# A change to a kernel

A Trainium2 kernel in raw Bass. Each change is traced through the code before it is run; then its result is given, and at the end why.

## The inputs

From the reference program:

~~~python
kernel_name = 'mk_seq_postln_d2_jaxref_r4_7f2bab'
~~~

The reference program's inputs, by name, type and shape:

~~~text
L0_attn_x: float32 [4, 1024, 256]
L0_attn_w_qkv: float32 [768, 256]
L0_attn_w_out: float32 [256, 256]
L0_ffn_W_r: float32 [256, 256]
L0_ffn_W_k: float32 [256, 256]
L0_ffn_W_v: float32 [256, 256]
L0_ffn_mu_r: float32 [256]
L0_ffn_mu_k: float32 [256]
L1_attn_Wq: float32 [256, 256]
L1_attn_bq: float32 [256]
L1_attn_Wk: float32 [256, 256]
L1_attn_bk: float32 [256]
L1_attn_Wv: float32 [256, 256]
L1_attn_bv: float32 [256]
L1_attn_Wo: float32 [256, 256]
L1_attn_bo: float32 [256]
L1_attn_random_features: float32 [16, 64]
L1_ffn_ln1_g: float32 [256]
L1_ffn_ln1_b: float32 [256]
L1_ffn_Wqkv: float32 [256, 768]
L1_ffn_Wproj: float32 [256, 256]
L1_ffn_ln2_g: float32 [256]
L1_ffn_ln2_b: float32 [256]
L1_ffn_Wgate: float32 [256, 8]
L1_ffn_W1: float32 [8, 256, 1024]
L1_ffn_b1: float32 [8, 1024]
L1_ffn_W2: float32 [8, 1024, 256]
L1_ffn_b2: float32 [8, 256]
~~~

## The kernel

This version passes the check below. Parts that the changes do not touch are left out, as marked.

~~~python
from collections import namedtuple
from contextlib import ExitStack
import numpy as np
import concourse.bass as bass
from concourse import mybir
ALU = mybir.AluOpType
ACT = mybir.ActivationFunctionType
AX = mybir.AxisListType
F32 = mybir.dt.float32
BF16 = mybir.dt.bfloat16
U32 = mybir.dt.uint32
P = 128
B, T, D = 4, 1024, 256
NT = T // P
NC = D // P
H, HD = 16, 16
HG = 4
NG = H // HG
WINDOW = 64
HALF = HD // 2
SCALE = HD ** -0.5
SLOTS = 6
KS = SLOTS * HD
KM = KS + 3
RING = 3
RING_COLUMNS = 1536
WQ = P + WINDOW
E_, F_, TOPK = 8, 1024, 2
N = B * T
CAP = 2 * N // E_
NF = F_ // P
CT = CAP // P
NEG = -2.0 ** 100
EPS = 1e-5
EARLY = 1
BANK = 512
DROPPED = 65536.0
def named(things):
    return namedtuple("Named", list(things))(*things.values())
def semaphores(nc, ctx, prefix, names):
    made = {n: ctx.enter_context(nc.semaphore(f"{prefix}_{n}")) for n in names.split()}
    return named(dict(made, all=[h for n, h in made.items() if not n.endswith("_gathered")]))
def dve_chain(dve, sem):
    count = [0]
    def link(ins):
        count[0] += 1
        ins.then_inc(sem, 1)
        dve.wait_ge(sem, count[0])
    return link
Step = namedtuple("Step", "engine cost after")
class Planner:
    LATE = {"PE": 0.2, "DVE": 0.14, "ACT": 0.14, "POOL": 0.1}
    LANDING = {"load": 4.5, "spread": 2.2, "source": 4.0, "x3_in": 3.0, "x3_out": 3.0, "x4_out": 3.0, "z_out": 3.0}
    def takes(self, x):
        return x[0] in self.TAKEN_BY and (x[0] != "values" or x[-1] == 0)
    def left_by(self, x):
        return (self.TAKEN_BY[x[0]],) + (x[1:-1] if x[0] == "values" else x[1:])
    def begin(self):
        self.steps, self.kinds = {}, {}
    def add(self, x, engine, cost, *after):
        mine = self.kinds.setdefault(x[0], [])
        self.steps[x] = Step(engine, cost, [y for y in after if y is not None] + mine[-1:])
        mine.append(x)
    def arrange(self):
        steps = self.steps
        order = {x: n for k in self.kinds.values() for n, x in enumerate(k)}
        followers = {x: [] for x in steps}
        for x, st in steps.items():
            for y in st.after:
                followers[y].append(x)
        waiting = {x: len(followers[x]) for x in steps}
        urgent, ends = {}, [x for x in steps if not followers[x]]
        while ends:
            x = ends.pop()
            st = steps[x]
            urgent[x] = st.cost + max([urgent[y] + (0.0 if steps[y].engine == st.engine else self.LANDING[x[0]]
                                                    if st.engine == "SP" else self.LATE[st.engine])
                                       for y in followers[x]], default=self.AHEAD.get((x[0], x[-1]), 0.0))
            for y in st.after:
                waiting[y] -= 1
                if not waiting[y]:
                    ends.append(y)
        queues = {}
        for kind, xs in self.kinds.items():
            queues.setdefault(steps[xs[0]].engine, []).append([list(reversed(xs))])
        free_at, done, banks, bank_free = {}, {}, {}, {b: 0.0 for b in self.BANKS}
        self.program = {e: [] for e in ("PE", "DVE", "ACT", "POOL", "SP")}
        self.bank, self.after, used = {}, {}, {}
        issue_of = {self.left_by(x): x for k in self.TAKEN_BY for x in self.kinds.get(k, []) if self.takes(x)}
        now, left = 0.0, len(steps)
        while left:
            soonest, moved = None, False
            for engine, lists in queues.items():
                at = free_at.get(engine, 0.0)
                best = None
                for (q,) in lists:
                    if not q:
                        continue
                    x = q[-1]
                    if any(y not in done for y in steps[x].after):
                        continue
                    ready = max([done[y] + (0.0 if steps[y].engine == engine else self.LANDING[y[0]] if steps[y].engine == "SP"
                                            else self.LATE[steps[y].engine]) for y in steps[x].after], default=0.0)
                    if self.takes(x):
                        b = min(bank_free, key=lambda k: bank_free[k])
                        ready = max(ready, bank_free[b])
                    start = max(at, ready)
                    if start > now:
                        soonest = start if soonest is None else min(soonest, start)
                    elif best is None or urgent[x] > urgent[best[0]]:
                        best = (x, q)
                if best is not None:
                    x, q = best
                    q.pop()
                    left -= 1
                    moved = True
                    end = now + steps[x].cost
                    free_at[engine] = done[x] = end
                    self.program[engine].append(x)
                    if self.takes(x):
                        b = min(bank_free, key=lambda k: bank_free[k])
                        self.bank[x], self.after[x] = b, used.get(b)
                        used[b] = x
                        bank_free[b] = float("inf")
                    if x in issue_of:
                        bank_free[self.bank[issue_of[x]]] = end + self.LATE[engine]
            if not moved:
                assert soonest is not None
                now = soonest
        self.order = order
        self.length = max(done.values())
SIGNAL = {}
for name, kinds in (("rows_turned", "oc_turn z_turn o_turn x1_turn x2_turn h_turn"),
                    ("rows_taken", "oc_take z_take o_take x1_take x2_take h_take"),
                    ("multiplied", "oc_pj pj r k0 v0 k1 v1 q1 out1"), ("rows_added", "oc_y y1 y3"),
                    ("measured", "z_var n1_var n2_var n3_var"), ("rooted", "z_root n1_root n2_root n3_root"),
                    ("scaled", "z_scale n1_scale n2_scale n3_scale"), ("act_applied", "z_act x1_act x2_act h_act x3_act"),
                    ("dve_applied", "z_dve x1_dve x2_dve h_dve x3_dve"), ("shifted", "dx mix_r mix_k"),
                    ("gate_done", "r_abs r_exp r_ln r_gate"), ("routed", "top index gates place"),
                    ("small_products", "logits position kv m a"), ("small_taken", "m_take a_take gexp"),
                    ("biased", "k1_sum v1_sum"), ("features", "k_feat q_feat")):
    SIGNAL.update({kind: name for kind in kinds.split()})
SINGLE = "x4 relu square r_low gated y2 stats2 residual k1_exp q_exp q_low kv_mask scatter x3_in x3_out x4_out z_out".split()
LAYER_KINDS = set(SIGNAL) | set(SINGLE)
LAYER_SEMS = " ".join(sorted(set(SIGNAL.values()) | set(SINGLE))) + " dve_link act_link"
class Plan(Planner):
    BANKS = tuple(range(8))
    TAKEN_BY = {"proj": "store", "fetch": "refill", "max": "reduce", "rows": "lines", "exp": "power", "out": "divide", "turn": "rest", "values": "collect",
                "back": "keep",
                "oc_turn": "oc_take", "oc_pj": "oc_y", "z_turn": "z_take", "logits": "top", "position": "place",
                "o_turn": "o_take", "pj": "y1", "x1_turn": "x1_take", "r": "r_low", "k0": "relu", "v0": "gated",
                "x2_turn": "x2_take", "k1": "k_feat", "v1": "v1_sum", "q1": "q_feat", "kv": "kv_mask", "m": "m_take",
                "a": "a_take", "out1": "y3", "h_turn": "h_take"}
    def __init__(self, order):
        self.batch, self.windowed = [b for b, w in order], [w for b, w in order]
        self.groups = len(order)
        self.units = [(g, h) for g in range(self.groups) for h in range(2)]
        self.of_kind = {x: [g for g in range(self.groups) if order[g] == x] for x in dict.fromkeys(order)}
        self.AHEAD = {}
        self.begin()
        self.describe()
        for b in range(B):
            self.describe_layer(b)
# ... lines 164 to 167 left out
    def place_of(self, g):
        return self.of_kind[self.batch[g], self.windowed[g]].index(g)
    def group_of(self, b, windowed, place):
        return self.of_kind[b, windowed][place]
    def projected(self, b, windowed):
        return NT * (self.group_of(b, windowed, NG - 1) // 2 + 1)
    def last_projected(self, b, windowed):
        return ("proj", self.group_of(b, windowed, NG - 1) // 2, NT - 1)
    def xa_left(self, b):
        return ("out1", 3, b - 1) if b == EARLY else self.last_projected(b, True)
    def count_shared(self):
        for xs in self.program.values():
            told = {}
            for x in xs:
                if x[0] in LAYER_KINDS:
                    name = SIGNAL.get(x[0], x[0])
                    self.order[x] = told.get(name, 0)
                    told[name] = self.order[x] + 1
    def query_cells(self, g, h):
        w = self.windowed[g]
        return [(t, max(P * t, BANK * h), min(BANK * (h + 1), P * t + WQ if w else T))
                for t in range(NT) if max(P * t, BANK * h) < min(BANK * (h + 1), P * t + WQ if w else T)]
    def key_spans(self, g, t):
        if self.windowed[g]:
            return [(max(0, P * t - WINDOW), P * t + P)]
        e = P * t + P
        return [(0, e)] if e <= BANK else [(0, BANK), (BANK, e)]
    def pieces(self, g, a, e):
        n = 2 if self.windowed[g] else 4 if e - a <= P else 2 if e - a <= 2 * P else 1
        return [(tuple(range(k, k + n)), a, e) for k in range(0, HG, n)]
    def final_values(self, g, h):
        return ("values",) + self.batch_of[g, h, self.query_cells(g, h)[-1][0]]
    def place_cells(self):
        self.batches, self.batch_of, self.column, self.freed_by = {}, {}, {}, {}
        at, held = 0, []
        for g, h in self.units:
            cells = self.query_cells(g, h)
            sizes = (3, 2) if len(cells) == 5 else (2,) * (len(cells) // 2)
            ends = [sum(sizes[:n + 1]) for n in range(len(sizes))]
            for n, end in enumerate(ends):
                self.batches[g, h, n] = cells[end - sizes[n]:end]
                for t, a, e in self.batches[g, h, n]:
                    if at + e - a > RING_COLUMNS:
                        at = 0
                    over = [x for x, y, z in held if y < at + e - a and z > at]
                    held = [x for x in held if x[0] not in over]
                    self.column[g, h, t], self.batch_of[g, h, t] = at, (g, h, n)
                    self.freed_by[g, h, t] = self.batch_of[over[-1]] if over else None
                    held.append(((g, h, t), at, at + e - a))
                    at += e - a
    def describe(self):
        groups, windowed, add = self.groups, self.windowed, self.add
        units = self.units
        def before(u, n):
            i = units.index(u) - n
            return units[i] if i >= 0 else None
        def name(kind, *at):
            x = (kind,) + at
            return x if x in self.steps else None
        turned, i = [], 0
# ... lines 228 to 234 left out
        def prep(j):
            b = self.batch[2 * j]
            rows = (("refill", 1, NC - 1, b) if b else None) if windowed[2 * j] else ("h_take", 1, NC - 1, b)
            for t in range(NT):
# ... lines 239 to 245 left out
                if t % 2:
# ... lines 247 to 253 left out
                    add(("low", j, q), "POOL", 1.2, ("mid", j, q))
                if j == 0 and t % 4 == 3:
                    load(0, t // 4)
            for g in (2 * j, 2 * j + 1):
                if g:
                    load(g)
        def load(g, y=None):
            last = ("power",) + self.last_piece(g - RING, 1) if g >= RING else None
            q = 3 if y is None else 2 * y + 1
            for part, kind in enumerate(("high", "mid", "low")):
                for a in range(2):
                    for slot in SLOTS_OF[a][part]:
                        add(("load", g, a, slot, y), "SP", 0.55 if y is not None else 1.05, (kind, g // 2, q), last)
        def unit(g, h):
# ... lines 268 to 278 left out
            last = name("reduce", g, 4 * h + 3, self.pieces(g, *self.key_spans(g, 4 * h + 3)[-1])[-1])
            if h and not windowed[g]:
                add(("least", g, h), "DVE", 0.1, last)
                last = ("least", g, h)
# ... lines 283 to 287 left out
        def softmax(g, h):
# ... lines 289 to 307 left out
            add(("out", g, h), "PE", 0.435, ("collect", g, h),
                *([] if self.place_of(g) else [self.known("x4_out", self.batch[g] - 2)] if windowed[g] else
                  [("o_turn", 1, EARLY), ("back", self.group_of(EARLY, True, 0), 1)] if not self.batch[g] else
                  [self.known(*x, self.batch[g] - 1) for x in (("z_out",), ("z_turn", 1, 1), ("x4", 3))]))
            add(("divide", g, h), "DVE", 0.7, ("out", g, h))
# ... lines 313 to 325 left out
    def known(self, *x):
        return x if 0 <= x[-1] < B else None
    def describe_norm(self, b, name, after, applied):
        for h in range(2):
            self.add((name + "_var", h, b), "DVE", 0.65, (after, 2 * h + 1, b))
            self.add((name + "_root", h, b), "ACT", 0.4, (name + "_var", h, b))
            self.add((name + "_scale", h, b), "DVE", 1.1, (name + "_root", h, b))
            for out in applied:
                for t in range(4 * h, 4 * h + 2):
                    read = ((("x3_act", t, b), ("x3_dve", t + 2, b)) if out == "h" else
                            (("x4", 2 * h + 1, b),) * 2 if out == "z" else (None, None))
                    self.add((out + "_act", t, b), "ACT", 0.51, (name + "_scale", h, b), read[0])
                    self.add((out + "_dve", t + 2, b), "DVE", 0.35, (name + "_scale", h, b), read[1])
    def describe_route(self, b):
        add = self.add
# ... lines 341 to 369 left out
    def describe_layer(self, b):
        def add(x, engine, cost, *after, other=()):
            self.add(x + (b,), engine, cost, *[y + (b,) if y and y[0] in LAYER_KINDS else y for y in after], *other)
        near = [self.group_of(b, True, p) for p in range(NG)]
# ... lines 374 to 439 left out
        for h in range(2):
            for c in range(NC):
                before = self.last_projected(b - 1, False) if b else self.last_projected(EARLY, True)
                add(("h_turn", h, c), "PE", 0.435, ("h_act", 4 * h + 1), ("h_dve", 4 * h + 3), before)
                add(("h_take", h, c), "ACT", 0.7, ("h_turn", h, c), before)
    def edges(self, cell, a, e):
        g, h, t = cell
        ahead = (a, min(e, P * t + P), True)
        behind = (max(a, P * t + WINDOW), e, False)
        return [x for x in ((ahead, behind) if self.windowed[g] else (ahead,)) if x[0] < x[1]]
    def last_piece(self, g, h):
        t, a, e = self.query_cells(g, h)[-1]
        return (g, h, t, self.pieces(g, a, e)[-1])
    def wait_bank(self, pe, x, s):
        y = self.after[x]
        if y is not None and y[0] not in LAYER_KINDS:
            x = self.left_by(y)
            pe.wait_ge({"proj": s.pj_read, "fetch": s.fetched, "max": s.max_read, "rows": s.rows_read, "turn": s.rest_done, "values": s.o_read, "exp": s.exp_done,
                        "out": s.out_read, "back": s.back_read}[y[0]], self.order[x] + 1)
        elif y is not None:
            self.done(pe, s, *self.left_by(y))
    def done(self, eng, s, *x):
        eng.wait_ge(s._asdict()[SIGNAL.get(x[0], x[0])], self.order[x] + 1)
SLOTS_OF = (((0, 1, 2), (3, 4), (5,)), ((0, 3, 5), (1, 4), (2,)))
def attend_and_pass_on(nc, u, s, x_dram, later, early_in, slots_gathered, slots_dram, z_dram, x4_dram):
    plan = Plan(ORDER)
    groups, order, windowed = plan.groups, plan.order, plan.windowed
    loaded = [h for n, h in s._asdict().items() if n.startswith("load")]
    rows_sent = (s.m_rows0, s.m_rows1)
    def o_of(g):
        return u.o if windowed[g] and plan.batch[g] != EARLY else u.y
    def in_bank(x, heads, w):
        n = len(heads)
        return u.psum[:, plan.bank[x], :].rearrange("p (h w) -> p h w", h=n)[:, :, 0:w]
    def rows_bank(x):
        return u.psum[:, plan.bank[x], :].bitcast(BF16)[:, 0:BANK]
    def split_of(q, part):
        return u.split[:, :, part, 2 * P * q:2 * P * q + 2 * P]
    def sums_of(g, h):
        return u.psum[:, plan.bank["values", g, h, 0], :]
    def turned_bank(j, q):
        return u.psum[:, plan.bank["turn", j, q], :].rearrange("p (a x) -> p a x", a=2)
    def probs_of(cell, a, e, y=None, z=None):
        at = plan.column[cell]
        return u.probs[:, :, at + (y or a) - a:at + (z or e) - a]
    def last_reduce(g, h):
        return ("reduce", g, 4 * h + 3, plan.pieces(g, *plan.key_spans(g, 4 * h + 3)[-1])[-1])
    def unit_number(g, h):
        return 2 * g + h
    def load_done(eng, g, y=None):
        if g:
            eng.wait_ge(loaded[g % RING], 16 * 2 * SLOTS * (g // RING + (g % RING > 0)))
        else:
            for n in range(2) if y is None else (y,):
                eng.wait_ge(loaded[RING + n], 16 * 2 * SLOTS)
    def done(eng, b, *x):
        plan.done(eng, s, *x, b)
    def bank_of(*x):
        return u.psum[:, plan.bank[x], :]
    def bank_pair(*x):
        return bank_of(*x).rearrange("p (t d) -> p t d", t=2)
    def half(h):
        return slice(BANK * h, BANK * h + BANK)
    def four(h):
        return slice(4 * h, 4 * h + 4)
    def product(pe, out, lhs, rhs, k):
        for t in range(2):
            for c in range(NC):
                ins = pe.matmul(out[:, D * t:D * t + D], lhs[:, c, P * (2 * k + t):P * (2 * k + t + 1)], rhs[:, c, :],
                                start=(c == 0), stop=(c == NC - 1))
        return ins
    def turned(pe, out, src, h, c):
        for t in range(4):
            ins = pe.transpose(out[:, P * t:P * t + P], src[:, 4 * h + t, P * c:P * c + P], u.id32[:, :])
        return ins
    def by_features(pe, out, weights, x, h, c):
        for a in range(NC):
            ins = pe.matmul(out, weights[:, a, P * c:P * c + P], x[:, a, half(h)], start=(a == 0), stop=(a == NC - 1))
        return ins
# ... lines 519 to 522 left out
    def norm_step(x):
        return x[0].split("_")[0], x[1]
    def both(name):
        return 2 if name == "n3" else 1
    sem = s._asdict()
    xa = u.xa[:, :, 1:T + 1]
    with nc.Block() as block:
        @block.sync
        def _(sp):
            for x in plan.program["SP"]:
# ... lines 533 to 537 left out
                elif kind == "load":
                    _, g, a, slot, y = x
                    part = [slot in slots for slots in SLOTS_OF[a]].index(True)
                    sp.wait_ge((s.high_done, s.mid_done, s.low_done)[part], 4 * (g // 2) + (4 if y is None else 2 * y + 2))
                    if g >= RING:
                        sp.wait_ge(s.exp_done, order[("power",) + plan.last_piece(g - RING, 1)] + 1)
                    cols = slice(0, T) if y is None else slice(BANK * y, BANK * y + BANK)
                    sp.dma_start(u.qk[g % RING][HD * slot:HD * slot + HD, HG * a:HG * a + HG, cols],
                                 u.split[HG * HD * (g % 2):HG * HD * (g % 2 + 1), a, part, cols]
                                 ).then_inc(loaded[g % RING if g else RING + y], 16)
                elif kind == "spread":
                    _, g, h = x
                    n = unit_number(g, h)
                    sp.wait_ge(s.rows_read, n + 1)
                    sp.dma_start(u.qk[g % RING][KS:KS + 3, 0:HG, BANK * h:BANK * h + BANK], u.mrow[n % 2][0:3 * HG, :]
                                 ).then_inc(rows_sent[n % 2], 16)
                elif kind == "x3_in":
                    sp.wait_ge(s.x3_out, 16 * (b + 1))
                    if b + 1 < B:
                        done(sp, b + 1, "out1", 3)
                    if b:
                        sp.wait_ge(s.x4_out, 16 * b)
                        sp.wait_ge(s.z_out, 16 * b)
                    sp.dma_start(u.o[:, :, :], x4_dram[T * b:T * b + T, :].rearrange("(t p) d -> p t d", p=P)
                                 ).then_inc(s.x3_in, 16)
                elif kind == "x3_out":
                    done(sp, b, "x3_act", 5)
                    done(sp, b, "x3_dve", 7)
                    sp.dma_start(x4_dram[T * b:T * b + T, :].rearrange("(t p) d -> p t d", p=P), u.x3[:, :, :]
                                 ).then_inc(s.x3_out, 16)
                elif kind == "x4_out":
                    done(sp, b, "x4", 3)
                    sp.dma_start(x4_dram[T * b:T * b + T, :].rearrange("(t p) d -> p t d", p=P), u.o[:, :, :]
                                 ).then_inc(s.x4_out, 16)
                else:
                    done(sp, b, "z_act", 5)
                    done(sp, b, "z_dve", 7)
                    sp.dma_start(z_dram[T * b:T * b + T, :].rearrange("(t p) d -> p t d", p=P), u.y[:, :, :]
                                 ).then_inc(s.z_out, 16)
            for n in range(2):
                sp.wait_ge(rows_sent[n], 16 * groups)
            for out in s.x3_out, s.x4_out, s.z_out:
                sp.wait_ge(out, 16 * B)
        @block.tensor
        def _(pe):
            for x in plan.program["PE"]:
                kind = x[0]
                if x in plan.bank:
                    plan.wait_bank(pe, x, s)
                if kind in LAYER_KINDS:
                    out = bank_of(*x)
                    x, b = x[:-1], x[-1]
                    if kind == "oc_turn":
                        pe.wait_ge(s.out_read, order[("divide", plan.group_of(b, False, 2 * x[2] + 1), x[1])] + 1)
                        ins = turned(pe, out, u.y, *x[1:])
                    elif kind == "oc_pj":
                        done(pe, b, "oc_take", x[1] // 2, 1)
                        ins = product(pe, out, u.xtr, u.wproj, x[1])
                    elif kind == "z_turn":
                        done(pe, b, "z_act", 4 * x[1] + 1)
                        done(pe, b, "z_dve", 4 * x[1] + 3)
                        ins = turned(pe, out, u.y, *x[1:])
                    elif kind == "logits":
                        done(pe, b, "z_take", 1, 1)
                        for t in range(NT):
                            for c in range(NC):
                                ins = pe.matmul(out[:, E_ * t:E_ * t + E_], u.xtr[:, c, P * t:P * t + P], u.wgate[:, c, :],
                                                start=(c == 0), stop=(c == NC - 1))
                    elif kind == "position":
                        done(pe, b, "index")
                        for t in range(NT):
                            part = out[:, E_ * t:E_ * t + E_]
                            pe.matmul(part, u.upto[:, :], u.chosen[:, t, :], start=True, stop=False)
                            for a in range(t):
                                pe.matmul(part, u.ones16[:, :], u.chosen[:, a, :], start=False, stop=False)
                            ins = pe.matmul(part, u.ones16[:, :], u.before[:, :], start=False, stop=True)
                    elif kind == "o_turn":
                        pe.wait_ge(s.out_read, order[("divide", plan.group_of(b, True, NG - 1), x[1])] + 1)
                        ins = turned(pe, out, u.y if b == EARLY else u.o, x[1], 1)
                    elif kind == "pj":
                        done(pe, b, "o_take", x[1] // 2)
                        pe.wait_ge(s.back_read, order[("keep", plan.group_of(b, True, 0), x[1] // 2)] + 1)
                        if b == 0 and x[1] == 0:
                            pe.wait_ge(later, 16 * len(LATER_WEIGHTS))
                        ins = product(pe, out, xa, u.wout, x[1])
                    elif kind == "x1_turn":
                        done(pe, b, "x1_act", 4 * x[1] + 1)
                        done(pe, b, "x1_dve", 4 * x[1] + 3)
                        ins = turned(pe, out, u.src, *x[1:])
                    elif kind == "r":
                        done(pe, b, "mix_r", x[1] // 2)
                        ins = product(pe, out, u.dx, u.wr, x[1] % 2)
                    elif kind == "k0":
                        done(pe, b, "mix_k", x[1])
                        ins = by_features(pe, out, u.wk0, u.xk, 0, x[2])
# ... lines 633 to 656 left out
                    elif kind == "m":
                        done(pe, b, "kv_mask")
                        for c in range(NC):
                            ins = pe.matmul(out[:, P * c:P * c + P], u.kvm[:, c, :], u.bg[:, :], start=True, stop=True)
                    elif kind == "a":
                        done(pe, b, "m_take")
                        for c in range(NC):
                            ins = pe.matmul(out[:, D * c:D * c + D], u.mt[:, c, :], u.wo1[:, c, :], start=True, stop=True)
                    elif kind == "out1":
                        done(pe, b, "a_take")
                        done(pe, b, "q_feat", x[1] // 2, 1)
                        ins = product(pe, out, xa, u.am, x[1])
                    elif kind == "h_turn":
                        done(pe, b, "h_act", 4 * x[1] + 1)
                        done(pe, b, "h_dve", 4 * x[1] + 3)
                        ins = turned(pe, out, u.src, *x[1:])
                    ins.then_inc(sem[SIGNAL.get(kind, kind)], 1)
                    continue
                g = x[1]
                n = order[x]
                q = u.qk[g % RING]
                if kind == "proj":
# ... lines 679 to 681 left out
                    b = plan.batch[2 * g]
                    if t == 0 and not first:
                        if not near:
                            done(pe, b, "h_take", 1, NC - 1)
                        elif b:
                            pe.wait_ge(s.fetched, 4 * b)
                    x_rows = u.xa[:, :, 1:T + 1] if near and b != EARLY else u.xt
                    for c in range(NC):
                        ins = pe.matmul(u.psum[:, plan.bank[x], 0:384].rearrange("p (a g y) -> p a g y", a=3, g=2),
                                        x_rows[:, c, P * t:P * t + P],
                                        (u.wqkv0 if near else u.wqkv1)[:, c, first:first + 2, :]
                                        .rearrange("p g (a y) -> p a g y", a=3), start=(c == 0), stop=(c == NC - 1))
                    ins.then_inc(s.pj_ready, 1)
                elif kind == "fetch":
# ... lines 696 to 700 left out
                    for t in range(4):
                        ins = pe.transpose(u.psum[:, plan.bank[x], P * t:P * t + P],
                                           (u.y if b == EARLY else u.src)[:, 4 * y + t, P * c:P * c + P], u.id32[:, :])
                    ins.then_inc(s.turned_back, 1)
# ... lines 705 to 710 left out
                elif kind == "max":
# ... lines 712 to 715 left out
                    if windowed[g]:
                        pe.matmul(out, u.id16[:, :], u.mask_q[:, :, WQ - (e - a):WQ], start=True, stop=True,
                                  skip_group_check=True)
                    elif last:
                        pe.matmul(out[:, :, P * t - a:P * t - a + P], u.id16[:, :],
                                  u.causal_q[:, :].unsqueeze(1).broadcast_to([P, len(heads), P]), start=True, stop=True,
                                  skip_group_check=True)
                    for i, h in enumerate(heads):
                        ins = pe.matmul(out[:, i, :], q[0:KS, h, P * t:P * t + P], q[0:KS, HG + h, a:e],
                                        start=not last, stop=True, skip_group_check=True)
                    ins.then_inc(s.max_ready, 1)
                elif kind == "rows":
                    pe.wait_ge(s.m_parts, n + 1)
                    for t in range(4):
                        ins = pe.transpose(rows_bank(x)[:, P * t:P * t + P], u.mparts[n % 2][:, 3 * HG * t:3 * HG * t + P], u.id16[:, :])
                    ins.then_inc(s.rows_ready, 1)
                elif kind == "exp":
# ... lines 733 to 735 left out
                    for i, h in enumerate(heads):
                        ins = pe.matmul(out[:, i, :], q[0:KM, HG + h, P * t:P * t + P], q[0:KM, h, a:e],
                                        start=True, stop=True, skip_group_check=True)
                    ins.then_inc(s.exp_ready, 1)
                elif kind == "values":
# ... lines 741 to 743 left out
                    for t, a, e in plan.batches[x[1:]]:
# ... lines 745 to 749 left out
                        for h in range(HG):
                            ins = pe.matmul(sums_of(g, h2)[32 * h:32 * h + 32, a - BANK * h2:e - BANK * h2], u.v[:, g % 4, t, (HD + 1) * h:(HD + 1) * h + 32],
                                            probs_of(cell, a, e)[:, h, :], start=(t == t0), stop=True,
                                            tile_position=(0, 32 * h), skip_group_check=True)
                    ins.then_inc(s.pv_done, 1)
                elif kind == "out":
                    h2 = x[2]
                    pe.wait_ge(s.o_read, n + 1)
                    for t in range(4):
                        ins = pe.transpose(u.psum[:, plan.bank[x], P * t:P * t + P],
                                           u.ot_sb[:, BANK * h2 + P * t:BANK * h2 + P * t + P], u.id32[:, :])
                    ins.then_inc(s.out_ready, 1)
                elif kind == "back":
                    y = x[2]
                    pe.wait_ge(s.out_read, order[("divide", g + 1, y)] + 1)
                    for t in range(4):
                        ins = pe.transpose(u.psum[:, plan.bank[x], P * t:P * t + P], o_of(g)[:, 4 * y + t, 0:P], u.id32[:, :])
                    ins.then_inc(s.back_ready, 1)
        @block.scalar
        def _(act):
            link = dve_chain(act, s.act_link)
            def take(b, x, turn, out, gain=None, offset=None):
                _, h, c = x
                done(act, b, turn, h, c)
                if gain is None:
                    return act.activation(out, bank_of(turn, h, c, b), ACT.Copy)
                return act.activation(out, bank_of(turn, h, c, b), ACT.Identity, scale=gain[:, c:c + 1], bias=offset[:, c:c + 1])
            for x in plan.program["ACT"]:
                kind = x[0]
                if kind in LAYER_KINDS:
# ... lines 780 to 788 left out
                    elif kind == "o_take":
# ... lines 790 to 792 left out
                        else:
                            act.wait_ge(s.pj_ready, plan.projected(b, True))
                        ins = act.activation(xa[:, 1, half(x[1])], bank_of("o_turn", x[1], b), ACT.Copy)
                    elif kind == "x1_take":
# ... lines 797 to 800 left out
                    elif kind == "h_take":
                        act.wait_ge(s.pj_ready, plan.projected(b - 1, False) if b else plan.projected(EARLY, True))
                        ins = take(b, x, "h_turn", u.xt[:, x[2], half(x[1])], u.ln1g, u.ln1b)
                    elif kind.endswith("_root"):
# ... lines 805 to 848 left out
                    elif kind == "a_take":
                        done(act, b, "a")
                        ins = act.activation(u.am[:, :, :].rearrange("p c x -> p (c x)"), bank_of("a", b), ACT.Copy)
                    ins.then_inc(sem[SIGNAL.get(kind, kind)], 1)
                    continue
                g = x[1]
# ... lines 855 to 894 left out
                elif kind == "keep":
# ... lines 896 to 899 left out
                    else:
                        act.wait_ge(s.pj_ready, plan.projected(plan.batch[g], True))
                    act.activation(xa[:, 0, BANK * y:BANK * y + BANK], u.psum[:, plan.bank[("back",) + x[1:]], :], ACT.Copy
                                   ).then_inc(s.back_read, 1)
# ... lines 904 to 911 left out
        def _(dve):
            chained = dve_chain(dve, s.dve_link)
            def sum_and_stats(b, x, product_kind, base, out, w):
                k = x[1]
                done(dve, b, product_kind, k)
                chained(dve.tensor_tensor(pair(out, k), bank_of(product_kind, k, b), pair(base, k), ALU.add))
                for t in (2 * k, 2 * k + 1):
                    ins = dve.bn_stats(w.bn[:, t, :], out[:, t, :])
                return ins
            for x in plan.program["DVE"]:
                kind = x[0]
                if kind in LAYER_KINDS:
# ... lines 924 to 1058 left out
                    elif kind == "place":
# ... lines 1060 to 1080 left out
                        ins = dve.tensor_tensor(u.before[:, :], u.before[:, :], u.count[:, :], ALU.add)
                    ins.then_inc(sem[SIGNAL.get(kind, kind)], 1)
                    continue
                g = x[1]
# ... lines 1085 to 1114 left out
                elif kind == "divide":
# ... lines 1116 to 1118 left out
                    if not windowed[g] and not plan.place_of(g) and not b:
                        done(dve, EARLY, "o_turn", 1)
                        dve.wait_ge(s.back_ready, order[("back", plan.group_of(EARLY, True, 0), 1)] + 1)
                    if not windowed[g] and not plan.place_of(g) and b:
                        dve.wait_ge(s.z_out, 16 * b)
# ... lines 1124 to 1137 left out
        def _(pool):
# ... lines 1139 to 1156 left out
            for x in plan.program["POOL"]:
                kind = x[0]
                if kind in LAYER_KINDS:
# ... lines 1160 to 1185 left out
                    elif kind == "q_low":
                        _, h, c = x
                        done(pool, b, "q_exp", h, c)
                        ins = pool.tensor_scalar(xa[:, c, half(h)], xa[:, c, half(h)], 1.0, None, ALU.min)
                    ins.then_inc(sem[SIGNAL.get(kind, kind)], 1)
                    continue
                n = order[x]
# ... lines 1193 to 1223 left out
ORDER = tuple([(0, True)] * NG + [x for b in range(B - 1) for x in [(b + 1, True)] * NG + [(b, False)] * NG] +
              [(B - 1, False)] * NG)
ROUND_SEMS = (LAYER_SEMS + " back_ready pj_ready pj_read product_done added turned high_done rest_done mid_done low_done "
            "src_in turned_back fetched back_read rows_ready rows_read max_ready max_read least_done m_parts m_rows0 m_rows1 "
            "exp_ready exp_done cleared pv_done o_read out_ready out_read chain " + " ".join(f"load{n}_in" for n in range(RING + 2)))
def constants():
# ... lines 1230 to 1232 left out
    def by_tile(x):
        return np.tile(x.reshape(NT, P, HD).transpose(1, 0, 2), HG).astype(np.float32)
# ... lines 1235 to 1237 left out
    return {
# ... lines 1239 to 1245 left out
        "c_next_token": (P * np.arange(NT)[None] + p).astype(np.uint32),
        "c_empty": np.repeat(np.stack([N + np.arange(P), 0 * np.arange(P)], 1).reshape(1, 2 * P), E_ * CT, 0).astype(np.uint32),
        "c_spare_rows": np.zeros((P, D), np.float32),
    }
def sbuf(nc, ctx, made, name, shape, dtype=F32):
    made[name] = ctx.enter_context(nc.sbuf_tensor(f"b_{name}", shape, dtype))
def attention_buffers(nc, ctx, u):
    sbuf(nc, ctx, u, "cossin", [P, 2, NT, HG * HD])
    sbuf(nc, ctx, u, "id16", [P, P], BF16)
    sbuf(nc, ctx, u, "mask_q", [P, 2, WQ], BF16)
    sbuf(nc, ctx, u, "causal_q", [P, P], BF16)
# ... lines 1257 to 1275 left out
def turn_tiles(pe, src, u, s, chunks=range(NC), half_ready=None):
    for h in range(2):
        if half_ready is not None:
            pe.wait_ge(half_ready, h + 1)
        for c in chunks:
            for t in range(4):
                ins = pe.transpose(u.psum[:, 2 * c + h, P * t:P * t + P], src[:, 4 * h + t, P * c:P * c + P], u.id32[:, :])
            ins.then_inc(s.turned, 1)
def take_turned(act, dst, u, s, before, gain=None, offset=None, chunks=range(NC)):
    for h in range(2):
        for n, c in enumerate(chunks):
            act.wait_ge(s.turned, before + len(chunks) * h + n + 1)
            d = dst[:, c, BANK * h:BANK * h + BANK]
            if gain is None:
                act.activation(d, u.psum[:, 2 * c + h, :], ACT.Copy).then_inc(s.taken, 1)
            else:
                act.activation(d, u.psum[:, 2 * c + h, :], ACT.Identity, scale=gain[:, c:c + 1],
                               bias=offset[:, c:c + 1]).then_inc(s.taken, 1)
def pair(x, k):
    return x[:, 2 * k:2 * k + 2, :].rearrange("p t d -> p (t d)")
def scatter_slots(pool, u, slots_dram, gathered):
    for k in range(TOPK):
        for t in range(NT):
            pool.indirect_dma_start(
                out=slots_dram, out_offset=bass.IndirectOffsetOnAxis(ap=u.write_at[:, k, t:t + 1], axis=0),
                in_=u.entry[:, k, t, :], in_offset=None, bounds_check=E_ * CAP - 1, oob_is_err=False
            ).then_inc(gathered, 16)
MOE_SEMS = ("consts_in w0_in w1_in rows_in floats entries_turned entries_taken x0_gathered x1_gathered turned taken "
            "h_ready h_done y_ready y_added y_done summed")
def load_expert(sp, e, u, s, w1_dram, w2_dram):
    sem = (s.w0_in, s.w1_in)[e % 2]
    sp.dma_start(u.w1[e % 2][:, :, :], w1_dram[e:e + 1, :, :].rearrange("o (c p) f -> p (o c) f", p=P)).then_inc(sem, 16)
    sp.dma_start(u.w2[e % 2][:, :, :], w2_dram[e:e + 1, :, :].rearrange("o (n p) d -> p (o n) d", p=P)).then_inc(sem, 16)
def gather_tokens(pool, e, u, s, z_dram):
    for t in range(CT):
        pool.indirect_dma_start(
            out=u.xg[e % 2][:, t, :], out_offset=None, in_=z_dram,
            in_offset=bass.IndirectOffsetOnAxis(ap=u.ids[:, CT * e + t:CT * e + t + 1], axis=0),
            bounds_check=N + P - 1, oob_is_err=True).then_inc((s.x0_gathered, s.x1_gathered)[e % 2], 16)
def experts(nc, u, s, slots_gathered, slots_dram, z_dram, w1_dram, b1_dram, w2_dram, b2_dram, x4_dram):
    weights_in = (s.w0_in, s.w1_in)
    gathered = (s.x0_gathered, s.x1_gathered)
    with nc.Block() as block:
        @block.sync
        def _(sp):
            sp.dma_start(u.b1[:, :], b1_dram).then_inc(s.consts_in, 16)
            sp.dma_start(u.b2b[:, :, :].rearrange("p e d -> p (e d)"),
                         b2_dram.rearrange("e d -> (e d)").unsqueeze(0).partition_broadcast(P)
                         .rearrange("p o d -> p (o d)")).then_inc(s.consts_in, 16)
            load_expert(sp, 0, u, s, w1_dram, w2_dram)
            sp.wait_ge(slots_gathered, 16 * TOPK * NT * B)
            sp.dma_start(u.slot_rows[:, :, :], slots_dram.rearrange("(r p) o -> r p o", p=P)).then_inc(s.rows_in, 16)
            load_expert(sp, 1, u, s, w1_dram, w2_dram)
            for e in range(2, E_):
                sp.wait_ge(s.y_ready, 4 * (e - 1))
                load_expert(sp, e, u, s, w1_dram, w2_dram)
        @block.gpsimd
        def _(pool):
            scatter_slots(pool, u, slots_dram, slots_gathered)
            pool.wait_ge(s.entries_taken, 2)
            gather_tokens(pool, 0, u, s, z_dram)
            gather_tokens(pool, 1, u, s, z_dram)
            for e in range(E_):
                for q in range(4):
                    pool.wait_ge(s.y_done, 4 * e + q + 1)
                    for t in range(2):
                        column = CT * e + 2 * q + t
                        if column:
                            pool.wait_ge(s.summed, 16 * column)
                        pool.indirect_dma_start(
                            out=x4_dram, out_offset=bass.IndirectOffsetOnAxis(ap=u.ids[:, column:column + 1], axis=0),
                            in_=u.ye[q][:, t, :], in_offset=None, bounds_check=N + P - 1, oob_is_err=True,
                            compute_op=ALU.add).then_inc(s.summed, 16)
                    if q == 0 and e + 2 < E_:
                        pool.wait_ge(s.turned, 4 * (e + 1))
                        gather_tokens(pool, e + 2, u, s, z_dram)
            pool.wait_ge(s.summed, 16 * E_ * CT)
        @block.tensor
        def _(pe):
            def turn(e):
                pe.wait_ge(gathered[e % 2], 16 * CT * (e // 2 + 1))
                for h in range(2):
                    for c in range(NC):
                        for t in range(4):
                            ins = pe.transpose(u.psum[:, 4 + 2 * c + h, P * t:P * t + P],
                                               u.xg[e % 2][:, 4 * h + t, P * c:P * c + P], u.id32[:, :])
                        ins.then_inc(s.turned, 1)
            pe.wait_ge(s.floats, 2)
            for x in range(2):
                pe.transpose(u.psum[:, x, 0:E_ * CT], u.slot_floats[:, x, :], u.id32[0:E_ * CT, 0:E_ * CT]
                             ).then_inc(s.entries_turned, 1)
            turn(0)
            for e in range(E_):
                pe.wait_ge(weights_in[e % 2], 32 * (e // 2 + 1))
                for n in range(NF):
                    for h in range(2):
                        k = 2 * n + h
                        if n == 0:
                            pe.wait_ge(s.taken, 4 * e + 2 * h + 2)
                        if k >= 4:
                            pe.wait_ge(s.h_done, 16 * e + k - 3)
                        elif e:
                            pe.wait_ge(s.y_added, 4 * (e - 1) + k + 1)
                        for c in range(NC):
                            ins = pe.matmul(u.psum[:, k % 4, :], u.w1[e % 2][:, c, P * n:P * n + P],
                                            u.xgt[:, c, BANK * h:BANK * h + BANK], start=(c == 0), stop=(c == NC - 1))
                        ins.then_inc(s.h_ready, 1)
                if e + 1 < E_:
                    turn(e + 1)
                pe.wait_ge(s.h_done, 16 * (e + 1))
                for q in range(4):
                    for t in range(2):
                        for n in range(NF):
                            ins = pe.matmul(u.psum[:, q, D * t:D * t + D],
                                            u.hid[:, n, P * (2 * q + t):P * (2 * q + t + 1)], u.w2[e % 2][:, n, :],
                                            start=(n == 0), stop=(n == NF - 1))
                    ins.then_inc(s.y_ready, 1)
        @block.scalar
        def _(act):
            def take(e):
                for h in range(2):
                    for c in range(NC):
                        act.wait_ge(s.turned, 4 * e + 2 * h + c + 1)
                        act.activation(u.xgt[:, c, BANK * h:BANK * h + BANK], u.psum[:, 4 + 2 * c + h, :], ACT.Identity,
                                       scale=u.ln2g[:, c:c + 1], bias=u.ln2b[:, c:c + 1]).then_inc(s.taken, 1)
            act.wait_ge(s.consts_in, 32)
            take(0)
            for e in range(E_):
                if e:
                    act.wait_ge(s.y_ready, 4 * e)
                for n in range(NF):
                    for h in range(2):
                        k = 2 * n + h
                        act.wait_ge(s.h_ready, 16 * e + k + 1)
                        act.activation(u.hid[:, n, BANK * h:BANK * h + BANK], u.psum[:, k % 4, :], ACT.Gelu,
                                       bias=u.b1[:, NF * e + n:NF * e + n + 1]).then_inc(s.h_done, 1)
                if e + 1 < E_:
                    take(e + 1)
        @block.vector
        def _(dve):
# ... lines 1416 to 1418 left out
            dve.wait_ge(s.entries_turned, 1)
            dve.tensor_copy(u.ids[:, :], u.psum[:, 0, 0:E_ * CT]).then_inc(s.entries_taken, 1)
            dve.wait_ge(s.entries_turned, 2)
            dve.tensor_copy(u.slot_gates[:, :], u.psum[:, 1, 0:E_ * CT]).then_inc(s.entries_taken, 1)
            dve.wait_ge(s.entries_taken, 2)
            dve.wait_ge(s.consts_in, 32)
            for e in range(E_):
                for q in range(4):
                    dve.wait_ge(s.y_ready, 4 * e + q + 1)
                    if e:
                        dve.wait_ge(s.summed, 16 * (CT * (e - 1) + 2 * q + 2))
                    dve.tensor_tensor(u.ye[q][:, :, :], u.psum[:, q, :].rearrange("p (t d) -> p t d", t=2),
                                      u.b2b[:, e:e + 1, :].broadcast_to([P, 2, D]), ALU.add).then_inc(s.y_added, 1)
                    dve.wait_ge(s.y_added, 4 * e + q + 1)
                    for t in range(2):
                        column = CT * e + 2 * q + t
                        ins = dve.tensor_scalar(u.ye[q][:, t, :], u.ye[q][:, t, :], u.slot_gates[:, column:column + 1],
                                                None, ALU.mult)
                    ins.then_inc(s.y_done, 1)
LAST_SEMS = ("var_ready ln_done root_ready scale_ready out_ready other_ready out_done chain "
# ... lines 1439 to 1444 left out
        def _(sp):
            def rows(dram, h):
                return dram[BANK * h:BANK * h + BANK, :].rearrange("(t p) d -> p t d", p=P)
            for h in range(halves):
                sp.dma_start(u.rows[:, 4 * h:4 * h + 4, :], rows(x4_dram, h)).then_inc(rows_in[h], 16)
            for h in range(halves):
                sp.wait_ge(s.out_ready, h + 1)
                sp.wait_ge(s.other_ready, h + 1)
                sp.dma_start(rows(out_dram.rearrange("b t d -> (b t) d"), h), u.rows[:, 4 * h:4 * h + 4, :]
                             ).then_inc(s.out_done, 16)
            sp.wait_ge(s.out_done, 16 * halves)
        @block.scalar
        def _(act):
            def apply(h):
                act.wait_ge(s.scale_ready, h + 1)
                for t in range(2):
                    i = 4 * h + t
                    ins = act.activation(u.rows[:, i, :], u.rows[:, i, :], ACT.Identity, scale=u.scales[:, i:i + 1],
                                         bias=u.shifts[:, i:i + 1])
                ins.then_inc(s.out_ready, 1)
# ... lines 1465 to 1476 left out
            def statistics(h):
                dve.wait_ge(rows_in[h], 16)
                for i in range(4 * h, 4 * h + 4):
                    ins = dve.bn_stats(u.last_bn[:, i, :], u.rows[:, i, :])
                link(ins)
                for i in range(4 * h, 4 * h + 4):
                    ins = dve.bn_aggr(u.last_mv[:, i, :], u.last_bn[:, i, :])
                link(ins)
                dve.tensor_scalar(u.last_var[:, 4 * h:4 * h + 4], u.last_mv[:, 4 * h:4 * h + 4, 1], EPS, None, ALU.add
                                  ).then_inc(s.var_ready, 1)
# ... lines 1487 to 1505 left out
def lasting_buffers(nc, ctx, u):
    for name, shape, dtype in (
            ("y", [P, NT, D], F32), ("id32", [P, P], F32),
            ("entry", [P, TOPK, NT, 2], U32), ("write_at", [P, TOPK, NT], U32), ("gate", [P, TOPK, NT], F32),
            ("ln2g", [P, NC], F32), ("ln2b", [P, NC], F32)):
        sbuf(nc, ctx, u, name, shape, dtype)
    u["psum"] = ctx.enter_context(nc.psum_tensor("b_psum", [P, 8, BANK], F32))
# ... lines 1513 to 1542 left out
    def parts(whole):
        at = [0]
        def some(*shape):
            size = int(np.prod(shape))
            x = whole[:, at[0]:at[0] + size]
            at[0] += size
            assert at[0] <= NC * D
            names = "abc"[:len(shape)]
            return x.rearrange(f"p ({' '.join(names)}) -> p {' '.join(names)}", **dict(zip(names[1:], shape[1:])))
        return some
    def norm_rows(some):
        return named({"bn": some(NT, 6), "mv": some(NT, 2), **{n: some(2, NT) for n in "var lnv root nt rstd shift".split()}})
# ... lines 1555 to 1562 left out
LATER_WEIGHTS = "wout wr wk0 wv0 wq1 wk1 wv1 wo1 wproj wqkv1".split()
def set_up(nc, ctx, made, a, slots_dram, z_dram, x4_dram, later, early_in):
    u = named(made)
    loaded = ctx.enter_context(nc.semaphore("weights_in"))
    s = semaphores(nc, ctx, "first", "turned taken")
    fixed = ctx.enter_context(nc.semaphore("fixed"))
    gram = ctx.enter_context(nc.semaphore("gram_ready"))
# ... lines 1570 to 1574 left out
    with nc.Block() as block:
# ... lines 1576 to 1593 left out
        def _(dve):
# ... lines 1595 to 1608 left out
            dve.wait_ge(gram, 1)
            dve.tensor_tensor(u.bg[:, :], u.psum[:, 4, 0:P], u.blocks[:, :], ALU.mult).then_inc(fixed, 1)
        @block.gpsimd
        def _(pool):
            for i in range(RING):
                pool.memset(u.qk[i][KS:KS + 32, HG:2 * HG, :], 1.0)
        @block.tensor
        def _(pe):
            pe.wait_ge(loaded, 16 * (count + 3))
            pe.matmul(u.psum[:, 4, 0:P], u.rft[:, :], u.rft[:, :], start=True, stop=True).then_inc(gram, 1)
            turn_tiles(pe, u.src, u, s)
        @block.scalar
        def _(act):
            take_turned(act, u.xa[:, :, 1:T + 1], u, s, 0)
def two_layers(nc, a, out):
    slots_dram = nc.dram_tensor("slots", (E_ * CAP, 2), U32, kind="Internal").ap()
    z_dram = nc.dram_tensor("normed", (N + P, D), F32, kind="Internal").ap()
    x4_dram = nc.dram_tensor("before_last_norm", (N + P, D), F32, kind="Internal").ap()
    with ExitStack() as ctx:
# ... lines 1628 to 1630 left out
        slots_gathered = ctx.enter_context(nc.semaphore("slots_gathered"))
# ... lines 1632 to 1634 left out
        with ExitStack() as layer:
# ... lines 1636 to 1638 left out
            later = ctx.enter_context(nc.semaphore("later_weights_in"))
            early_in = ctx.enter_context(nc.semaphore("early_rows_in"))
# ... lines 1641 to 1670 left out
def kernel(**inputs):
# ... lines 1672 to 1674 left out
    def rows(w):
        return np.ascontiguousarray(w.reshape(NC, P, -1).transpose(1, 0, 2))
    def cols(v):
        return np.ascontiguousarray(v.reshape(-1, P).T)
    def grouped(w):
        return np.ascontiguousarray(w.reshape(NC, P, 3, NG, HG * HD).transpose(1, 0, 3, 2, 4).reshape(P, NC, NG, 192))
# ... lines 1681 to 1699 left out
    for name, v in arrays.items():
        sent["in_" + name] = np.ascontiguousarray(v)
        a[name] = nc.dram_tensor("in_" + name, v.shape, mybir.dt.from_np(v.dtype), kind="ExternalInput").ap()
    out = nc.dram_tensor("out", (B, T, D), F32, kind="ExternalOutput").ap()
    two_layers(nc, a, out)
    return run(nc, [sent], core_ids=[0]).results[0]["out"]
~~~

## The check

Each version is built for the chip and then run in the instruction-level simulator with its race detector on. The run must end, and the outputs must be finite and agree with the reference within bounds. A version can fail by a data race, a semaphore race, a deadlock, NaN or inf, wrong values, a read of memory that it has not written, or a refusal by the build. The simulator fills memory that was never written with NaN and refuses most reads of bytes that still belong to an earlier tile. The race detector takes semaphore waits and drains, with what follows from them, as order. Queue order serves between TensorE's matmuls and transposes, except in the row-tile case below; on another engine it does not order a compute instruction's write after an earlier compute instruction's read, whatever the distance. It also counts as data races, when nothing orders them, two engines on one PSUM bank and 32-partition quadrant, reads included; two matmuls from different row tiles of one tiling mode into one bank and quadrant; and two Pool instructions in which different Q7 cores both read or both write the same 16 partitions, the cores being counted from each operand's start partition. A wait on an engine's compute instruction covers its earlier compute instructions. Most reads of SBUF or PSUM bytes last written under another tensor's name are refused, padding included.

## Change 1, to the kernel above

~~~diff
--- before.py
+++ after.py
@@ -1340,8 +1340,8 @@
                     pool.wait_ge(s.y_done, 4 * e + q + 1)
                     for t in range(2):
                         column = CT * e + 2 * q + t
-                        if column:
-                            pool.wait_ge(s.summed, 16 * column)
+                        if e and q == 0 and t == 0:
+                            pool.wait_ge(s.summed, 16 * CT * e)
                         pool.indirect_dma_start(
                             out=x4_dram, out_offset=bass.IndirectOffsetOnAxis(ap=u.ids[:, column:column + 1], axis=0),
                             in_=u.ye[q][:, t, :], in_offset=None, bounds_check=N + P - 1, oob_is_err=True,
~~~

### Trace

1. The diff has one hunk, in the GpSimd block of `experts`. The wait `pool.wait_ge(s.summed, 16 * column)` before every accumulating scatter but the first is replaced by `pool.wait_ge(s.summed, 16 * CT * e)`, issued only at `e > 0, q == 0, t == 0`. It touches the semaphore `s.summed`, the DRAM tensor `x4_dram` (written with `compute_op=ALU.add`), the sources `u.ye[q]` and the index columns `u.ids[:, column:column + 1]`.

2. Constants: N = 4096, CAP = 2·4096/8 = 1024, CT = 8, so `column = 8e + 2q + t` runs 0..63. Each scatter does `.then_inc(s.summed, 16)`; the total is 1024, matching the last wait `16 * E_ * CT`.

3. Before the change: column c waits for 16c, with exactly c scatters issued. One scatter is in flight at a time, and the value 16k means columns 0..k-1 have landed.

4. After the change, Pool's waits on `s.summed`: none for e = 0; 128 at e = 1; 512 at e = 4; 896 at e = 7; 1024 at the end. Can a different set of increments meet these? At the wait for 128e exactly 8e scatters have been issued, so all of them are needed. These waits are exact. They are also reachable, as every scatter counted was issued before the wait.

5. The other waiter on `s.summed` is on the vector engine: `if e: dve.wait_ge(s.summed, 16 * (CT * (e - 1) + 2 * q + 2))`. It guards the overwrite of `u.ye[q]` by `dve.tensor_tensor`, against the scatters of columns 8(e-1)+2q and 8(e-1)+2q+1, which read `u.ye[q]`. Values for e = 1: q = 0 waits 32, q = 1 waits 64, q = 2 waits 96, q = 3 waits 128. For e = 4: 416, 448, 480, 512. For e = 7: 800, 832, 864, 896.

6. Which scatters can be in flight when the vector engine waits for 32 (e = 1, q = 0)? In its program order it has already raised `s.y_done` to 4 for expert 0. Pool's only waits inside expert 0 are now `s.y_done` 1..4, plus `pool.wait_ge(s.turned, 4 * (e + 1))` at q = 0, which is met by `turn(0)`. None of them waits on a scatter's completion. So columns 0..7 can all be outstanding on `s.summed` together.

7. Does 32 then still mean columns 0 and 1? The Trainium skill, page "DMA: Bandwidth & Descriptors", states that each of the 16 engines posts its own +1, and that with two DMAs in flight on one semaphore a wait can pass before the earlier has fully landed, because the later one's early completions fill the count. Issue order on the Pool queue gives no completion order across engines. The value 32 can be made from columns 0 and 1, from columns 2 and 5, or from four increments of each of eight scatters. The wait can be met by different increments. The same holds for 64 and 96; only q = 3 (128) needs all eight. The pattern repeats for every e up to 7: 800 is 768 plus any 32 from expert 6's scatters.

8. What follows that wait: `dve.tensor_tensor(u.ye[0]...)` for expert 1 writes bytes that columns 0 and 1 read. Does another wait order them? `dve.wait_ge(s.y_ready, 5)` comes from TensorE, which waits on `weights_in`, `taken`, `h_done`, `y_added` and `gathered`. The gather behind `turn(2)` is issued after columns 0 and 1 but signals `s.x0_gathered`, a different semaphore, and is a different DMA. The write-after-read on `u.ye[0]` thus hangs on the ambiguous count, and is met after that wait.

9. Do scatters of one expert now overlap in `x4_dram`? A token picks two experts, and across experts the wait for 128e separates the accumulates. Within one expert a real token holds one slot if the two choices differ, so real rows are disjoint. Empty slots come from `"c_empty"` with ids `N + np.arange(P)`, repeated for every one of the 64 columns. Two columns of one expert with an empty slot at the same partition p would both accumulate into row 4096 + p, with no wait between them. The mean load per expert is 8192/8 = 1024 = CAP. An overlap needs an expert with more than 128 empty slots, spanning columns 6 and 7, if slots fill from the front. That depends on the routing data. The lines that compute `place` are left out and are not guessed at.

10. Deadlock: a wait was only removed or moved to a smaller set, and step 4 shows the new one reachable. No cycle is added, no space or operand changes.

11. Weighing: an ambiguous wait exists whatever the data, from e = 1 on, since nothing orders the scatters of one expert among themselves. The race on `u.ye[0]` follows from it and comes later. The spare-row overlap in `x4_dram` could come earlier only if expert 0 is short by more than 128 tokens, which is possible and not certain. The forecast is a semaphore race on `s.summed` at the vector engine's wait, with a data race second.

Verdict before the run: it fails with a semaphore race (chance of passing: 6 in 100).

### Result

The version failed with a data race.

~~~text
RaceCondition: Single-core race (core 0)
READ(before_last_norm) without proper synchronization with prior op WRITE(before_last_norm) that updates moe_summed to 16, but this READ only waited on moe_summed >= 0. Both are SDMA packets (numbered per (queue, engine) ring, over the whole run, in the order their producers registered them): prior is packet #80 on SWDGE queue 0 (qPoolDynamic) engine 0; current is packet #81 on SWDGE queue 0 (qPoolDynamic) engine 0: same ring (engine 0), but no packet from #80 up to (not including) #81 carries DMB, and a bit on the later packet itself orders nothing before it. Remedy: DMB on the earlier packet [cut]
Prior Instruction I-25385 :  PL DMACopy out=[dt.float32@before_last_norm_set:[[256, 4224], [1, 256]]] in=[dt.float32@b_ye0_set:[[512, 128], [1, 256]], dt.uint32@b_ids_set:[[64, 128], [1, 1]], R[Pool_val_4223_25383]] queue=qPoolDynamic mode=Copy oob_is_err=True cce_op=AluOpType.add single_packet=False ant_dge_precooked=False  update:S[moe_summed]+=16
Current Instruction I-25388 :  PL DMACopy out=[dt.float32@before_last_norm_set:[[256, 4224], [1, 256]]] in=[dt.float32@b_ye0_set+256:[[512, 128], [1, 256]], dt.uint32@b_ids_set+1:[[64, 128], [1, 1]], R[Pool_val_4223_25386]] queue=qPoolDynamic mode=Copy oob_is_err=True cce_op=AluOpType.add single_packet=False ant_dge_precooked=False  update:S[moe_summed]+=16
~~~

## Why change 1 failed

Another version passed the same check. Against the failing version:

~~~diff
--- before.py
+++ after.py
@@ -32,6 +32,9 @@
 CT = CAP // P
 NEG = -2.0 ** 100
 EPS = 1e-5
+LEAST_IDLE = 1.0
+FILLED = 0.6
+FILLER = 0.064
 EARLY = 1
 BANK = 512
 DROPPED = 65536.0
@@ -86,13 +89,14 @@
         free_at, done, banks, bank_free = {}, {}, {}, {b: 0.0 for b in self.BANKS}
         self.program = {e: [] for e in ("PE", "DVE", "ACT", "POOL", "SP")}
         self.bank, self.after, used = {}, {}, {}
+        self.idle = {}
         issue_of = {self.left_by(x): x for k in self.TAKEN_BY for x in self.kinds.get(k, []) if self.takes(x)}
         now, left = 0.0, len(steps)
         while left:
             soonest, moved = None, False
             for engine, lists in queues.items():
                 at = free_at.get(engine, 0.0)
-                best = None
+                best, at = None, free_at.get(engine, 0.0)
                 for (q,) in lists:
                     if not q:
                         continue
@@ -115,6 +119,7 @@
                     left -= 1
                     moved = True
                     end = now + steps[x].cost
+                    self.idle[x] = now - at
                     free_at[engine] = done[x] = end
                     self.program[engine].append(x)
                     if self.takes(x):
@@ -584,6 +589,9 @@
                 kind = x[0]
                 if x in plan.bank:
                     plan.wait_bank(pe, x, s)
+                    for n in range(int(FILLED * plan.idle[x] / FILLER) if plan.idle[x] > LEAST_IDLE else 0):
+                        pe.matmul(u.psum[:, plan.bank[x], 0:P], u.id16[:, :], u.id16[:, :], start=True, stop=True,
+                                  skip_group_check=True)
                 if kind in LAYER_KINDS:
                     out = bank_of(*x)
                     x, b = x[:-1], x[-1]
@@ -1340,8 +1348,8 @@
                     pool.wait_ge(s.y_done, 4 * e + q + 1)
                     for t in range(2):
                         column = CT * e + 2 * q + t
-                        if e and q == 0 and t == 0:
-                            pool.wait_ge(s.summed, 16 * CT * e)
+                        if column:
+                            pool.wait_ge(s.summed, 16 * column)
                         pool.indirect_dma_start(
                             out=x4_dram, out_offset=bass.IndirectOffsetOnAxis(ap=u.ids[:, column:column + 1], axis=0),
                             in_=u.ye[q][:, t, :], in_offset=None, bounds_check=N + P - 1, oob_is_err=True,
~~~

The reported pair is columns 0 and 1 of expert 0: I-25385 (`b_ye0_set`, `b_ids_set`) and I-25388 (`b_ye0_set+256`, `b_ids_set+1`). `if e and q == 0 and t == 0` is false for e = 0, so only `s.y_done` precedes them, and the second "only waited on moe_summed >= 0". With `compute_op=ALU.add` it reads `before_last_norm`, which the first writes.

The rule: an accumulating DMA must be ordered after an earlier DMA that writes the same bytes, as by a wait on its completion semaphore, and a shared ring does not order its read after that write. The message says so, as does the Trainium skill, page "DMA: Bandwidth & Descriptors". Both destinations are printed as the whole tensor, `[[256, 4224], [1, 256]]`, 4096 + 128 rows. The message names no row. Two empty slots sharing row N + p would fit; in columns 0 and 1 that needs expert 0 to hold fewer than 128 tokens if slots fill from the front.

The repair, `if column: pool.wait_ge(s.summed, 16 * column)`, makes column 1 wait for 16 and leaves one scatter in flight. It stands in the original kernel and is a cure. It also makes the vector engine's waits on `s.summed` exact, so the passing version also lacks the ambiguous wait that the trace ranked first. Its other hunks add filler matmuls in `attend_and_pass_on` and touch neither the scatters nor `s.summed`.

On a chip this pair loses sums only where rows coincide, which the printed code shows only for spare rows. The ambiguous counts guarding `u.ye[q]` are a hazard by that page (not run).

The trace in hindsight. Step 9 asked the right question and narrowed it: "real rows are disjoint", "That depends on the routing data". The code shows `out=x4_dram` whole, `compute_op=ALU.add`, and no wait between t = 0 and t = 1 at e = 0. That pair is issued long before the wait for 32 at e = 1, which step 11 ranked first.

Step 7's "from columns 2 and 5" is false: an engine's increment lands after its earlier writes. Four engines finishing all eight scatters does give 32.

Step 8 dismissed the gather too quickly. `s.y_ready` 5 follows `turn(2)`, whose gather is issued after columns 0 and 1, and all 16 engines post for it. On a chip `u.ye[0]` is likely covered there, leaving the waits for 64 and 96 exposed (not run). The counts in steps 2, 4, 5 and 9 hold.

To carry over. When a completion wait between accumulating indirect DMAs into one DRAM tensor is thinned, examine the first two DMAs left without a wait: the later reads its destination, the queue does not order them, and their rows may coincide, spare rows included. Rank that pair ahead of faults that arise on later trips.
